# A change to a kernel

A Trainium2 kernel in raw Bass. Each change is traced through the code before it is run; then its result is given, and at the end why.

## The inputs

From the reference program:

~~~python
kernel_name = 'mk_seq_preln_d1_jaxref_r4_3d0f44'
_drawn_inputs = setup_inputs
def setup_inputs(seed: int=0):
    np.random.seed(seed)
    _w = jnp.asarray
    def _L0_attn_setup():
        import jax, jax.numpy as jnp
        import numpy as np
        HIDDEN = 1024
        NUM_HEADS = 32
        HEAD_DIM = HIDDEN // NUM_HEADS
        def _fp8_roundtrip(x):
            return x.astype(jnp.float8_e4m3fn).astype(jnp.float32)
        key = jax.random.key(seed)
        ks = jax.random.split(key, 10)
        B, S = (2, 1024)
        hidden_states = jax.random.normal(ks[0], (B, S, HIDDEN), dtype=jnp.float32)
        scale = 0.02
        def lin(kw, kb):
            w = jax.random.normal(kw, (HIDDEN, HIDDEN), dtype=jnp.float32) * scale
            b = jax.random.normal(kb, (HIDDEN,), dtype=jnp.float32) * scale
            return (w, b)
        wq, bq = lin(ks[1], ks[2])
        wk, bk = lin(ks[3], ks[4])
        wv, bv = lin(ks[5], ks[6])
        wl, bl = lin(ks[7], ks[8])
        wq, bq = (_fp8_roundtrip(wq), _fp8_roundtrip(bq))
        wk, bk = (_fp8_roundtrip(wk), _fp8_roundtrip(bk))
        wv, bv = (_fp8_roundtrip(wv), _fp8_roundtrip(bv))
        return {'hidden_states': hidden_states, 'wq': wq, 'bq': bq, 'wk': wk, 'bk': bk, 'wv': wv, 'bv': bv, 'wl': wl, 'bl': bl}
    _L0_attn_in = _L0_attn_setup()
    def _L0_ffn_setup():
        import jax, jax.numpy as jnp
        import numpy as np
        B, S, D_IN, D_OUT = (2, 512, 1024, 1024)
        E, K, R = (8, 2, 16)
        SCALING = 32.0 / 16.0
        key = jax.random.key(seed)
        ks = jax.random.split(key, 6)
        x = jax.random.normal(ks[0], (B, S, D_IN), dtype=jnp.float32)
        gate_w = jax.random.normal(ks[1], (E, D_IN), dtype=jnp.float32) * 0.02
        base_w = jax.random.normal(ks[2], (D_OUT, D_IN), dtype=jnp.float32) * 0.02
        base_b = jax.random.normal(ks[3], (D_OUT,), dtype=jnp.float32) * 0.02
        lora_A = jax.random.normal(ks[4], (E, R, D_IN), dtype=jnp.float32) * 0.02
        lora_B = jax.random.normal(ks[5], (E, D_OUT, R), dtype=jnp.float32) * 0.02
        return {'x': x, 'gate_w': gate_w, 'base_w': base_w, 'base_b': base_b, 'lora_A': lora_A, 'lora_B': lora_B}
    _L0_ffn_in = _L0_ffn_setup()
    _d = {'L0_attn_hidden_states': _L0_attn_in['hidden_states'], 'L0_attn_wq': _L0_attn_in['wq'], 'L0_attn_bq': _L0_attn_in['bq'], 'L0_attn_wk': _L0_attn_in['wk'], 'L0_attn_bk': _L0_attn_in['bk'], 'L0_attn_wv': _L0_attn_in['wv'], 'L0_attn_bv': _L0_attn_in['bv'], 'L0_attn_wl': _L0_attn_in['wl'], 'L0_attn_bl': _L0_attn_in['bl'], 'L0_ffn_gate_w': _L0_ffn_in['gate_w'], 'L0_ffn_base_w': _L0_ffn_in['base_w'], 'L0_ffn_base_b': _L0_ffn_in['base_b'], 'L0_ffn_lora_A': _L0_ffn_in['lora_A'], 'L0_ffn_lora_B': _L0_ffn_in['lora_B']}
    _x0 = _d['L0_attn_hidden_states']
    _d['L0_attn_hidden_states'] = jax.random.normal(jax.random.fold_in(jax.random.key(seed), 1), (2, 2048, 1024), dtype=_x0.dtype)
    del _x0
    return _d
def setup_inputs(seed=0):
    import zlib
    import numpy as np
    out = dict(_drawn_inputs(seed))
    spreads = {}
    factors = {'L0_attn_bq': 31.796, 'L0_attn_bk': 25.72, 'L0_attn_bv': 8.0, 'L0_ffn_base_b': 3.589}
    for name, (base, spread) in spreads.items():
        noise = np.random.default_rng([zlib.crc32(name.encode()), seed]).standard_normal(out[name].shape)
        drawn = base * np.exp(spread * noise) if base else spread * noise
        out[name] = jnp.asarray(drawn.astype(out[name].dtype))
    for name, factor in factors.items():
        out[name] = (out[name] * factor).astype(out[name].dtype)
    return out
~~~

## The kernel

This version passes the check below. Parts that the changes do not touch are left out, as marked.

~~~python
from contextlib import ExitStack
import concourse.bass as bass
from concourse import mybir
P = 128
QD = 32
NQ = P // QD
HID = 1024
HEADS = 32
HD = HID // HEADS
assert HD == QD and HEADS == QD
KC = HID // P
HALF = 512
NB = HID // HALF
EXPERTS = 8
RANK = 16
ER = EXPERTS * RANK
AG = ER + EXPERTS
LORA_SCALING = 32.0 / 16.0
LN_EPS = 1e-5
X_SCALE_EXP = 8
W_SCALE_EXP = 14
SCORE_SCALE = 1.0 / float(HD) ** 0.5
ALU = mybir.AluOpType
ACT = mybir.ActivationFunctionType
AX = mybir.AxisListType
F32 = mybir.dt.float32
F16 = mybir.dt.float16
I32 = mybir.dt.int32
# ... lines 29 to 34 stand in the diff
        def sb(name, shape, dt=F32):
            return ctx.enter_context(nc.sbuf_tensor(name, shape, dt))
        def ps(name, shape, dt=F32):
# ... lines 38 to 45 stand in the diff
        bias = {g: sb(f"bias_{g}", [P, HID]) for g in GROUPS}
        ident = sb("ident", [P, P])
        expert_no = sb("expert_no", [P, EXPERTS])
# ... lines 49 to 55 stand in the diff
        w_clamped = sb("w_clamped", [P, NG])
        w_exp = sb("w_exp", [P, NG], I32)
        w_scale_bits = sb("w_scale_bits", [P, NG], I32)
        w_undo_bits = sb("w_undo_bits", [P, NG], I32)
        w_scale = w_scale_bits[:, :].bitcast(F32)
        w_undo = w_undo_bits[:, :].bitcast(F32)
        lora_scale0 = sb("lora_scale0", [P, 1])
        lora_scale = sb("lora_scale", [P, 1])
        block_diag_len = QD * P
        work = sb("work", [P, block_diag_len + 9 * HID])
        at = [0]
        def carve(n):
# ... lines 68 to 75 stand in the diff
        soft = carve(HID)
        pt = carve(HID)
        assert at[0] == KC * HID
        ld = carve(HID)
        xn = carve(HID)
# ... lines 81 to 89 stand in the diff
        turned3 = turned.rearrange("p (t c) -> p t c", t=QD)
        x_hi = sb("x_hi", [P, KC, P], F16)
        x_lo = sb("x_lo", [P, KC, P], F16)
        x2_hi = sb("x2_hi", [P, KC, P], F16)
        x2_lo = sb("x2_lo", [P, KC, P], F16)
        low = sb("low", [P, ER])
        low_t = sb("low_t", [P, P])
        stats = sb("stats", [P, 2, 2, 6])
        mv = sb("mv", [P, 2, 2])
# ... lines 99 to 104 left out
        logits = sb("logits", [P, EXPERTS])
# ... lines 106 to 108 left out
        gap = sb("gap", [P, 1])
        e2 = sb("e2", [P, 1])
        e_sum = sb("e_sum", [P, 1])
        w1 = sb("w1", [P, 1])
        w2 = sb("w2", [P, 1])
        hot1 = sb("hot1", [P, EXPERTS])
        hot2 = sb("hot2", [P, EXPERTS])
        w_full = sb("w_full", [P, EXPERTS])
        acc = [ps(f"acc{i}", [P, HALF]) for i in range(3)]
# ... lines 118 to 124 stand in the diff
        consts_set = sem("consts_set")
        sum_chunk = sem("sum_chunk")
        max_part = sem("max_part")
        max_all = sem("max_all")
        scale_step = sem("scale_step")
        scale_ready = sem("scale_ready")
# ... lines 131 to 136 stand in the diff
        flag_ready = sem("flag_ready")
        w_lo_done = sem("w_lo_done")
        diag_zero = sem("diag_zero")
        lora_scaled = sem("lora_scaled")
        ld_loaded = sem("ld_loaded")
        res_loaded = sem("res_loaded")
        y_stored = sem("y_stored")
        mv1 = sem("mv1")
        var1 = sem("var1")
        root1 = sem("root1")
        rstd1 = sem("rstd1")
        xn1_ready = sem("xn1_ready")
# ... lines 149 to 151 left out
        k_acc = sem("k_acc")
        q_acc = sem("q_acc")
        v_acc = sem("v_acc")
        k_biased = sem("k_biased")
        q_biased = sem("q_biased")
        v_biased = sem("v_biased")
# ... lines 158 to 179 left out
        x2t_done = sem("x2t_done")
# ... lines 181 to 187 left out
        no_ready = sem("no_ready")
        e_summed = sem("e_summed")
        w1_ready = sem("w1_ready")
        w2_ready = sem("w2_ready")
        hots_ready = sem("hots_ready")
        full_ready = sem("full_ready")
        low_ready = sem("low_ready")
        low_turned = sem("low_turned")
        lowt_ready = sem("lowt_ready")
# ... lines 197 to 202 stand in the diff
            return ap[bass.ds(t * P, P), :]
        def pipeline(eng, step, tail):
            step(0, prev=False, nxt=True)
            with eng.Fori(1, T - 1) as t:
                step(t, prev=True, nxt=True)
            step(T - 1, prev=True, nxt=False)
            tail(T)
# ... lines 210 to 229 stand in the diff
                sp.wait_ge(base_free, 2 * p + 4)
                sp.dma_start(rows(out, p), y).then_inc(y_stored, 16)
            def step(t, prev, nxt):
                if prev and nxt:
                    sp.wait_ge(xn1_ready, t + 1)
                    sp.dma_start(ld, rows(x, t + 1)).then_inc(ld_loaded, 16)
                if prev:
                    sp.wait_ge(x1_ready, t)
                    sp.dma_start(res, rows(x, t)).then_inc(res_loaded, 16)
                    store(t - 1)
            pipeline(sp, step, lambda t: store(t - 1))
            sp.wait_ge(y_stored, 16 * (T + 1))
        @block.gpsimd
        def _(pool):
            def root(t, i, mv_ready, var_ready, root_ready, rstd_ready):
                pool.wait_ge(mv_ready, t + 1)
                nc.gpsimd.tensor_tensor(var[:, i:i + 1], mv[:, i, 1:2], eps[:, :], ALU.add).then_inc(var_ready, 1)
                pool.wait_ge(var_ready, t + 1)
                nc.gpsimd.tensor_tensor(root_var[:, i:i + 1], var[:, i:i + 1], pow_half[:, :],
                                        ALU.pow).then_inc(root_ready, 1)
                pool.wait_ge(root_ready, t + 1)
                nc.gpsimd.tensor_tensor(rstd[:, i:i + 1], root_var[:, i:i + 1], x_scale[:, :],
                                        ALU.mult).then_inc(rstd_ready, 1)
            nc.gpsimd.memset(ident[:, :], 0.0).then_inc(ident_zero, 1)
            pool.wait_ge(ident_zero, 1)
            nc.gpsimd.affine_select(out=ident[:, :], in_=ident[:, :], compare_op=ALU.not_equal, fill=1.0, base=0,
                                    pattern=[[-1, P]], channel_multiplier=1).then_inc(consts_set, 1)
            for e in range(EXPERTS):
                nc.gpsimd.memset(expert_no[:, e:e + 1], float(e)).then_inc(consts_set, 1)
            nc.gpsimd.memset(eps[:, :], LN_EPS).then_inc(consts_set, 1)
            nc.gpsimd.memset(pow_half[:, :], -0.5).then_inc(consts_set, 1)
            nc.gpsimd.memset(x_scale[:, :], 2.0 ** X_SCALE_EXP).then_inc(consts_set, 1)
# ... lines 262 to 271 stand in the diff
            def base_bias(p):
# ... lines 273 to 279 stand in the diff
            def step(t, prev, nxt):
                if nxt:
                    pool.wait_ge(xn1_ready, t + 1)
                    root(t + 1, 0, mv1, var1, root1, rstd1)
                if prev:
                    norm2(t - 1)
                pool.drain()
                pool.wait_ge(diag_zero, 1)
                pool.wait_ge(qt_ready, t + 1)
                if prev:
                    pool.wait_ge(ctx_acc, t)
                spread(qdiag_ready)
                if prev:
                    base_bias(t - 1)
                else:
                    pool.wait_ge(lo_flagged, 1)
                    nc.gpsimd.partition_all_reduce(lo_flag_all[:, :], lo_flag[:, :], P, RMAX).then_inc(lo_reduced, 1)
                pool.drain()
                pool.wait_ge(diag_zero, 1)
                pool.wait_ge(vt_ready, t + 1)
                pool.wait_ge(scored, t + 1)
                spread(vdiag_ready)
            def tail(t):
                norm2(t - 1)
                base_bias(t - 1)
# ... lines 305 to 318 stand in the diff
                    act.wait_ge(done, 2 * t + h + 1)
                    c = KC // 2
                    nc.scalar.copy(dst[:, h * c:(h + 1) * c, :],
# ... lines 322 to 334 stand in the diff
                nc.scalar.activation(e2[:, :], gap[:, :], ACT.Exp).then_inc(e2_ready, 1)
            def low_copy(p):
                act.wait_ge(low_turned, p + 1)
                nc.scalar.copy(low_t[:, :], low_ps[:, 0:P]).then_inc(lowt_ready, 1)
            def step(t, prev, nxt):
                act.wait_ge(qt_ready, t + 1)
# ... lines 341 to 346 stand in the diff
                if nxt:
                    act.wait_ge(v_acc, 2 * t + 2)
                    rows_hi(t + 1, x_hi, xt_done, xhi_ready)
                if prev:
                    low_copy(t - 1)
                act.wait_ge(shifted, t + 1)
                nc.scalar.activation(soft, soft, ACT.Exp, scale=SCORE_SCALE).then_inc(exped, 1)
                act.wait_ge(vt_ready, t + 1)
                act.wait_ge(scored, t + 1)
                spread(vdiag_ready)
            def tail(t):
                rows_hi(t - 1, x2_hi, x2t_done, x2hi_ready)
                gate_exp(t - 1)
                low_copy(t - 1)
            pipeline(act, step, tail)
        @block.vector
# ... lines 363 to 369 stand in the diff
                dve.wait_ge(max_all, j + 1)
                nc.vector.tensor_scalar(w_clamped[:, j:j + 1], w_max[:, j:j + 1], 2.0 ** -90, None,
                                        ALU.max).then_inc(scale_step, 1)
                dve.wait_ge(scale_step, 2 * j + 1)
                nc.vector.tensor_single_scalar(w_exp[:, j:j + 1], w_clamped[:, j:j + 1].bitcast(I32), 0x7F800000,
                                               ALU.bitwise_and).then_inc(scale_step, 1)
                dve.wait_ge(scale_step, 2 * j + 2)
                nc.vector.tensor_scalar(w_scale_bits[:, j:j + 1], w_exp[:, j:j + 1], -1.0,
                                        float((W_SCALE_EXP + 254) << 23), ALU.mult, ALU.add).then_inc(scale_ready, 1)
                nc.vector.tensor_scalar(w_undo_bits[:, j:j + 1], w_exp[:, j:j + 1],
# ... lines 380 to 417 stand in the diff
            def ln_stats(i, src, mean_ready):
                for h in range(2):
                    nc.vector.bn_stats(stats[:, i, h, :], src[:, h * HALF:(h + 1) * HALF])
                dve.drain()
                nc.vector.bn_aggr(mv[:, i, :], stats[:, i, :, :].rearrange("p a b -> p (a b)")).then_inc(mean_ready, 1)
            def normalise(t, i, src, rstd_ready, ready):
                dve.wait_ge(rstd_ready, t + 1)
                nc.vector.tensor_scalar(xn, src, mv[:, i, 0:1], rstd[:, i:i + 1], ALU.subtract,
                                        ALU.mult).then_inc(ready, 1)
            def rows_lo(t, dst, hi, hi_ready, ready):
                c = KC // 2
                for h in range(2):
                    dve.wait_ge(hi_ready, 2 * t + h + 1)
                    nc.vector.tensor_tensor(dst[:, h * c:(h + 1) * c, :],
                                            turn_ps[:, h * HALF:(h + 1) * HALF].rearrange("p (k n) -> p k n", k=c),
                                            hi[:, h * c:(h + 1) * c, :], ALU.subtract).then_inc(ready, 1)
            def add_bias(t, n, g, j, bank, acc_done, biased):
                dve.wait_ge(acc_done, 2 * t + n + 1)
                s = slice(n * HALF, (n + 1) * HALF)
                nc.vector.scalar_tensor_tensor(out=ev[:, s], in0=acc[bank][:, :], scalar=w_undo[:, j:j + 1],
                                               in1=bias[g][:, s], op0=ALU.mult, op1=ALU.add).then_inc(biased, 1)
            ev_heads = ev.rearrange("p (h d) -> p h d", h=HEADS)
            dve.wait_ge(ld_loaded, 16)
# ... lines 441 to 453 stand in the diff
                dve.wait_ge(best_ready, p + 1)
                nc.vector.tensor_tensor(gap[:, :], best[:, 1:2], best[:, 0:1], ALU.subtract).then_inc(gap_ready, 1)
                nc.vector.max_index(best_at[:, :], best[:, :], logits[:, :]).then_inc(best_found, 1)
                dve.wait_ge(best_found, p + 1)
                nc.vector.tensor_copy(best_no[:, :], best_at[:, :]).then_inc(no_ready, 1)
                dve.wait_ge(e2_ready, p + 1)
                nc.vector.tensor_scalar(e_sum[:, :], e2[:, :], 1.0, None, ALU.add).then_inc(e_summed, 1)
                dve.wait_ge(e_summed, p + 1)
                nc.vector.reciprocal(w1[:, :], e_sum[:, :]).then_inc(w1_ready, 1)
                dve.wait_ge(w1_ready, p + 1)
                nc.vector.tensor_tensor(w2[:, :], e2[:, :], w1[:, :], ALU.mult).then_inc(w2_ready, 1)
                dve.wait_ge(no_ready, p + 1)
                nc.vector.tensor_scalar(hot1[:, :], expert_no[:, :], best_no[:, 0:1], w1[:, 0:1], ALU.is_equal,
                                        ALU.mult).then_inc(hots_ready, 1)
                dve.wait_ge(w2_ready, p + 1)
                nc.vector.tensor_scalar(hot2[:, :], expert_no[:, :], best_no[:, 1:2], w2[:, 0:1], ALU.is_equal,
                                        ALU.mult).then_inc(hots_ready, 1)
                dve.wait_ge(hots_ready, 2 * p + 2)
                nc.vector.tensor_tensor(w_full[:, :], hot1[:, :], hot2[:, :], ALU.add).then_inc(full_ready, 1)
                dve.wait_ge(full_ready, p + 1)
                nc.vector.scalar_tensor_tensor(
                    out=low[:, :].rearrange("p (e r) -> p e r", e=EXPERTS),
                    in0=acc[0][:, 0:ER].rearrange("p (e r) -> p e r", e=EXPERTS), scalar=lora_scale[:, 0:1],
                    in1=w_full[:, :].unsqueeze(2).to_broadcast([P, EXPERTS, RANK]),
                    op0=ALU.mult, op1=ALU.mult).then_inc(low_ready, 1)
            def finish(p, n):
                s = slice(n * HALF, (n + 1) * HALF)
# ... lines 481 to 487 stand in the diff
                nc.vector.transpose(ev_heads, attn_ps[:, :].rearrange("p (t h) -> p h t", t=QD)
                                    ).then_inc(ctx_turned, 1)
                dve.wait_ge(ctx_turned, p + 1)
                dve.wait_ge(res_loaded, 16 * (p + 1))
                dve.wait_ge(base_free, 2 * p + 2)
                nc.vector.tensor_tensor(x1, ev, res, ALU.add).then_inc(x1_ready, 1)
                dve.wait_ge(x1_ready, p + 1)
            def norm2(p):
# ... lines 496 to 506 stand in the diff
                nc.vector.transpose(kt.rearrange("p (t h) -> p h t", t=QD), ev_heads).then_inc(kt_ready, 1)
                dve.wait_ge(kt_ready, t + 1)
# ... lines 509 to 519 stand in the diff
                nc.vector.transpose(turned.rearrange("p (t h) -> p h t", t=QD), ev_heads).then_inc(qt_ready, 1)
# ... lines 521 to 537 stand in the diff
                                    ev.rearrange("p (h d) -> p d h", h=HEADS)).then_inc(vt_ready, 1)
                dve.wait_ge(vt_ready, t + 1)
                if prev:
                    gating(t - 1)
                if nxt:
                    dve.wait_ge(v_acc, 2 * t + 2)
                    rows_lo(t + 1, x_lo, x_hi, xhi_ready, xlo_ready)
                if not prev:
                    flag_low_parts()
                dve.wait_ge(scored, t + 1)
                scores = attn_ps[:, :].rearrange("p (t c) -> p t c", t=QD)
                s3 = soft.rearrange("p (t c) -> p t c", t=QD)
                nc.vector.tensor_reduce(top[:, :], scores, AX.X, ALU.max).then_inc(top_ready, 1)
# ... lines 551 to 558 stand in the diff
                nc.vector.reciprocal(inv[:, :], den[:, :]).then_inc(inv_ready, 1)
# ... lines 560 to 565 stand in the diff
                nc.vector.transpose(pt, soft).then_inc(pt_ready, 1)
                if prev:
                    finish(t - 1, 1)
                else:
                    publish_flag()
                dve.wait_ge(pt_ready, t + 1)
            def tail(t):
                attention_end(t - 1)
                ln_stats(1, x1, mv2)
                norm2(t - 1)
                rows_lo(t - 1, x2_lo, x2_hi, x2hi_ready, x2lo_ready)
                gating(t - 1)
                dve.wait_ge(y_stored, 16 * t)
                finish(t - 1, 0)
                finish(t - 1, 1)
            pipeline(dve, step, tail)
        @block.tensor
        def _(pe):
            pe.wait_ge(consts_set, EXPERTS + 4)
            def turn_rows(t, xn_ready, done):
                pe.wait_ge(xn_ready, t + 1)
                for k in range(KC):
                    mm = nc.tensor.transpose(turn_ps[:, k * P:(k + 1) * P], xn[:, k * P:(k + 1) * P], ident[:, :])
                    if k % (KC // 2) == KC // 2 - 1:
                        mm.then_inc(done, 1)
            def attend_one(moving, i):
                return nc.tensor.matmul(attn_ps[:, i * QD:(i + 1) * QD], diag[:, i, :],
                                        moving[:, i * QD:(i + 1) * QD], start=True, stop=True)
            def project(t, g, n, bank, done, any_low, moving=None, first=0, attended=None):
                cols = slice(n * HALF, (n + 1) * HALF)
                dst = acc[bank][:, :]
                for k in range(KC):
                    nc.tensor.matmul(dst, x_hi[:, k, :], w_hi[g][:, k, cols], start=(k == 0), stop=False)
                    if moving is not None:
                        attend_one(moving, first + k)
                if any_low is None:
                    for k in range(KC):
                        nc.tensor.matmul(dst, x_hi[:, k, :], w_lo[g][:, k, cols], start=False, stop=False)
                else:
                    with pe.If(any_low > 0):
                        for k in range(KC):
                            nc.tensor.matmul(dst, x_hi[:, k, :], w_lo[g][:, k, cols], start=False, stop=False)
                for k in range(KC):
                    mm = nc.tensor.matmul(dst, x_lo[:, k, :], w_hi[g][:, k, cols], start=False, stop=(k == KC - 1))
                    if k == KC - 1:
                        mm.then_inc(done, 1)
                    if moving is not None:
# ... lines 613 to 618 stand in the diff
                dst = acc[0][:, 0:AG]
                for k in range(KC):
                    nc.tensor.matmul(dst, x2_hi[:, k, :], ag_hi[:, k, :], start=(k == 0), stop=False)
                    nc.tensor.matmul(dst, x2_hi[:, k, :], ag_lo[:, k, :], start=False, stop=False)
                    mm = nc.tensor.matmul(dst, x2_lo[:, k, :], ag_hi[:, k, :], start=False, stop=(k == KC - 1))
                mm.then_inc(ag_acc, 1)
            def turn_low(p):
                pe.wait_ge(low_ready, p + 1)
                nc.tensor.transpose(low_ps[:, 0:P], low[:, :], ident[:, :]).then_inc(low_turned, 1)
            def dense(n, moving=None, tokens=range(0)):
                cols = slice(n * HALF, (n + 1) * HALF)
                dst = acc[1 + n][:, :]
                parts = ((x2_hi, w_hi["base"]), (x2_hi, w_lo["base"]), (x2_lo, w_hi["base"]))
# ... lines 632 to 639 left out
            def dense_lora(p):
                pe.wait_ge(lowt_ready, p + 1)
                for n in range(NB):
                    nc.tensor.matmul(acc[1 + n][:, :], low_t[:, :], lora_up[:, n * HALF:(n + 1) * HALF],
                                     start=False, stop=True).then_inc(base_acc, 1)
            def context_ready(p):
                pe.wait_ge(vdiag_ready, NQ * (p + 1))
                pe.wait_ge(pt_ready, p + 1)
            turn_rows(0, xn1_ready, xt_done)
            any_low = [None]
            def step(t, prev, nxt):
# ... lines 651 to 657 stand in the diff
                if prev:
                    pe.wait_ge(base_free, 2 * t - 1)
                    context_ready(t - 1)
                project(t, "k", 1, 1, k_acc, any_low[0], moving=pt if prev else None)
# ... lines 662 to 679 stand in the diff
                if nxt:
                    if prev:
                        pe.wait_ge(x2lo_ready, 2 * t)
                    turn_rows(t + 1, xn1_ready, xt_done)
                pe.wait_ge(kt_ready, t + 1)
                pe.wait_ge(qdiag_ready, NQ * (t + 1))
                if prev:
                    pe.wait_ge(ctx_turned, t)
                    pe.wait_ge(v_biased, 2 * t + 1)
                    dense(0, kt, range(3 * KC))
                    turn_low(t - 1)
                    pe.wait_ge(v_biased, 2 * t + 2)
                    dense(1, kt, range(3 * KC, QD))
                    dense_lora(t - 1)
                else:
# ... lines 695 to 700 stand in the diff
                context_ready(t - 1)
                for i in range(QD):
                    small = attend_one(pt, i)
                small.then_inc(ctx_acc, 1)
                turn_rows(t - 1, xn2_ready, x2t_done)
                pe.wait_ge(low_ready, t - 1)
                experts(t - 1)
                pe.wait_ge(base_free, 2 * t)
# ... lines 709 to 713 left out
def kernel(**inputs):
# ... lines 715 to 720 left out
    B, S, D = x.shape
    arrays = {
# ... lines 723 to 725 left out
        "agT_dram": np.concatenate([get("L0_ffn_lora_A").reshape(ER, D).T, get("L0_ffn_gate_w").T], axis=1),
        "lora_b_dram": get("L0_ffn_lora_B").transpose(0, 2, 1).reshape(ER, D),
# ... lines 728 to 731 left out
    args = [nc.dram_tensor(n, a.shape, mybir.dt.from_np(a.dtype), kind="ExternalInput").ap()
# ... lines 733 to 737 left out
~~~

## The check

Each version is built for the chip and then run in the instruction-level simulator with its race detector on. The run must end, and the outputs must be finite and agree with the reference within bounds. A version can fail by a data race, a semaphore race, a deadlock, NaN or inf, wrong values, a read of memory that it has not written, or a refusal by the build. The simulator fills memory that was never written with NaN and refuses most reads of bytes that still belong to an earlier tile. The race detector takes semaphore waits and drains, with what follows from them, as order. Queue order serves between TensorE's matmuls and transposes, except in the row-tile case below; on another engine it does not order a compute instruction's write after an earlier compute instruction's read, whatever the distance. It also counts as data races, when nothing orders them, two engines on one PSUM bank and 32-partition quadrant, reads included; two matmuls from different row tiles of one tiling mode into one bank and quadrant; and two Pool instructions in which different Q7 cores both read or both write the same 16 partitions, the cores being counted from each operand's start partition. A wait on an engine's compute instruction covers its earlier compute instructions. Most reads of SBUF or PSUM bytes last written under another tensor's name are refused, padding included.

## Change 1, to the kernel above

~~~diff
--- before.py
+++ after.py
@@ -29,6 +29,8 @@
 U32 = mybir.dt.uint32
 RMAX = bass.bass_isa.ReduceOp.max
 GROUPS = ("k", "q", "v", "base")
+MATRICES = ("k", "ag", "q", "v", "base")
+K_, AG_, Q_, V_, BASE_ = range(len(MATRICES))
 def block_kernel(nc, x, wT, agT, lora_b, biases, out):
     T = x.shape[0] // P
     with ExitStack() as ctx:
@@ -38,8 +40,12 @@
             return ctx.enter_context(nc.psum_tensor(name, shape, dt))
         def sem(name):
             return ctx.enter_context(nc.semaphore(name))
-        w_hi = {g: sb(f"w_hi_{g}", [P, KC, HID], F16) for g in GROUPS}
-        w_lo = {g: sb(f"w_lo_{g}", [P, KC, HID], F16) for g in GROUPS}
+        w_hi = {g: sb(f"w_hi_{g}", [P, KC, HID], F16) for g in ("k", "q")}
+        w_lo = {g: sb(f"w_lo_{g}", [P, KC, HID], F16) for g in ("k", "q")}
+        v_parts = sb("v_parts", [P, 2, KC, HID], F16)
+        base_parts = sb("base_parts", [P, KC, 2, HID], F16)
+        w_hi["v"], w_lo["v"] = v_parts[:, 0, :, :], v_parts[:, 1, :, :]
+        w_hi["base"], w_lo["base"] = base_parts[:, :, 0, :], base_parts[:, :, 1, :]
         ag_hi = sb("ag_hi", [P, KC, AG], F16)
         ag_lo = sb("ag_lo", [P, KC, AG], F16)
         lora_up = sb("lora_up", [P, HID])
@@ -49,7 +55,7 @@
         eps = sb("eps", [P, 1])
         pow_half = sb("pow_half", [P, 1])
         x_scale = sb("x_scale", [P, 1])
-        NG = len(GROUPS) + 1
+        NG = len(MATRICES)
         w_chunk_sum = sb("w_chunk_sum", [P, NG, KC])
         w_part_max = sb("w_part_max", [P, NG])
         w_max = sb("w_max", [P, NG])
@@ -68,8 +74,6 @@
             at[0] += n
             return work[:, at[0] - n:at[0]]
         stage = work[:, 0:KC * HID].rearrange("p (k n) -> p k n", k=KC)
-        ag_stage = work[:, 0:KC * AG].rearrange("p (k n) -> p k n", k=KC)
-        AG_CHUNKS = -(-KC * AG // HID)
         diag = carve(block_diag_len).rearrange("p (t c) -> p t c", t=QD)
         res = carve(HID)
         x1 = carve(HID)
@@ -81,9 +85,21 @@
         ev = carve(HID)
         kt = carve(HID)
         turned = carve(HID)
+        ag_stage = work[:, at[0] - 2 * HID:at[0] - 2 * HID + KC * AG].rearrange("p (k n) -> p k n", k=KC)
+        assert KC * AG <= 2 * HID
+        q_stage = v_parts[:, :, :, :].rearrange("p a k n -> p (a k n)").bitcast(F32).rearrange(
+            "p (k n) -> p k n", k=KC)
+        base_slots = base_parts[:, :, :, :].rearrange("p k a n -> p (k a n)").bitcast(F32).rearrange(
+            "p (k n) -> p k n", k=KC)
+        HK = KC // 2
+        staged = {"k": [stage[:, k, :] for k in range(KC)],
+                  "ag": [ag_stage[:, k, :] for k in range(KC)],
+                  "q": [q_stage[:, k, :] for k in range(KC)],
+                  "v": [stage[:, k, :] for k in range(KC)],
+                  "base": [base_slots[:, HK + k, :] if k < HK else stage[:, k, :] for k in range(KC)]}
+        order = {g: [*range(KC)] if g in ("ag", "base") else [*range(HK, KC), *range(HK)] for g in MATRICES}
         y = kt
-        lo_bits = sb("lo_bits", [P, 3])
-        lo_float = sb("lo_float", [P, 1])
+        lo_top = sb("lo_top", [P, 1])
         lo_flag = sb("lo_flag", [P, 1])
         lo_flag_all = sb("lo_flag_all", [P, 1])
         lo_flag_int = sb("lo_flag_int", [P, 1], I32)
@@ -118,7 +134,7 @@
         turn_ps = ps("turn_ps", [P, HID])
         attn_ps = ps("attn_ps", [P, HID])
         low_ps = ps("low_ps", [P, HALF])
-        w_loaded = [sem(f"w_loaded{k}") for k in range(KC)]
+        w_loaded = {g: [sem(f"w_{g}_loaded{k}") for k in range(KC)] for g in GROUPS}
         ag_loaded = sem("ag_loaded")
         const_loaded = sem("const_loaded")
         ident_zero = sem("ident_zero")
@@ -131,6 +147,7 @@
         undo_ready = sem("undo_ready")
         w_hi_act = sem("w_hi_act")
         w_hi_dve = sem("w_hi_dve")
+        lo_squared = sem("lo_squared")
         lo_step = sem("lo_step")
         lo_flagged = sem("lo_flagged")
         lo_reduced = sem("lo_reduced")
@@ -197,6 +214,7 @@
         base_acc = sem("base_acc")
         base_free = sem("base_free")
         block = ctx.enter_context(nc.Block())
+        ACT_QUADRANTS, POOL_QUADRANTS = (0, 1, 2), (3,)
         ACT_HI = 5
         n_split = NG * KC
         def rows(ap, t):
@@ -210,20 +228,24 @@
         @block.sync
         def _(sp):
             sp.dma_start(ld, rows(x, 0)).then_inc(ld_loaded, 16)
-            for j in range(len(GROUPS)):
-                for k in range(KC):
-                    if j:
-                        sp.wait_ge(w_lo_done, (j - 1) * KC + k + 1)
-                    sp.dma_start(stage[:, k, :], wT[j, k * P:(k + 1) * P, :]).then_inc(w_loaded[k], 16)
-                if j == 0:
-                    for b, g in enumerate(GROUPS):
-                        sp.dma_start(bias[g][:, :], biases[b:b + 1, :].to_broadcast([P, HID])).then_inc(
-                            const_loaded, 16)
-                    sp.dma_start(lora_up[:, :], lora_b).then_inc(const_loaded, 16)
-                    sp.wait_ge(xn1_ready, 1)
-                    sp.dma_start(ld, rows(x, 1)).then_inc(ld_loaded, 16)
-            sp.wait_ge(w_lo_done, (len(GROUPS) - 1) * KC + AG_CHUNKS)
+            def load(g):
+                src = wT[GROUPS.index(g)]
+                for k in order[g]:
+                    if g == "v":
+                        sp.wait_ge(w_lo_done, order["k"].index(k) + 1)
+                    elif g == "base" and k >= HK:
+                        sp.wait_ge(w_lo_done, V_ * KC + order["v"].index(k) + 1)
+                    sp.dma_start(staged[g][k], src[k * P:(k + 1) * P, :]).then_inc(w_loaded[g][k], 16)
+            load("k")
             sp.dma_start(ag_stage, agT.rearrange("(k p) n -> p k n", p=P)).then_inc(ag_loaded, 16)
+            load("q")
+            for b, g in enumerate(GROUPS):
+                sp.dma_start(bias[g][:, :], biases[b:b + 1, :].to_broadcast([P, HID])).then_inc(const_loaded, 16)
+            sp.dma_start(lora_up[:, :], lora_b).then_inc(const_loaded, 16)
+            sp.wait_ge(xn1_ready, 1)
+            sp.dma_start(ld, rows(x, 1)).then_inc(ld_loaded, 16)
+            load("v")
+            load("base")
             sp.wait_ge(w_lo_done, n_split)
             sp.dma_start(res, rows(x, 0)).then_inc(res_loaded, 16)
             def store(p):
@@ -262,10 +284,12 @@
             pool.wait_ge(consts_set, EXPERTS + 4)
             root(0, 0, mv1, var1, root1, rstd1)
             for j in range(NG):
+                if j == BASE_:
+                    pool.wait_ge(w_lo_done, BASE_ * KC)
+                    nc.gpsimd.memset(diag, 0.0).then_inc(diag_zero, 1)
+                    pool.drain()
                 pool.wait_ge(max_part, j + 1)
                 nc.gpsimd.partition_all_reduce(w_max[:, j:j + 1], w_part_max[:, j:j + 1], P, RMAX).then_inc(max_all, 1)
-            pool.wait_ge(w_lo_done, n_split)
-            nc.gpsimd.memset(diag, 0.0).then_inc(diag_zero, 1)
             pool.wait_ge(const_loaded, 16 * (len(GROUPS) + 1))
             def norm2(p):
                 root(p, 1, mv2, var2, root2, rstd2)
@@ -273,7 +297,7 @@
                 pool.wait_ge(xn2_ready, p + 1)
                 nc.gpsimd.tensor_tensor(x1, x1, bias["base"][:, :], ALU.add).then_inc(x1_biased, 1)
             def spread(ready):
-                for g in (2, 3):
+                for g in POOL_QUADRANTS:
                     s = slice(g * QD, (g + 1) * QD)
                     nc.gpsimd.tensor_copy(diag[s, :, s], turned3[s, :, :]).then_inc(ready, 1)
                     pool.drain()
@@ -305,14 +329,26 @@
             pipeline(pool, step, tail)
         @block.scalar
         def _(act):
-            def prepare(j, staged, hi, loaded, count):
-                for k in range(KC):
-                    act.wait_ge(loaded[k], count)
-                    nc.scalar.activation(hi[:, k, :], staged[:, k, :], ACT.Abs,
+            magnitudes = [part[:, :, :].rearrange("p k n -> p (k n)") for part in (x2_hi, x2_lo)]
+            def sums(g):
+                j = MATRICES.index(g)
+                for i, k in enumerate(order[g]):
+                    if g == "ag":
+                        act.wait_ge(ag_loaded, 16)
+                    else:
+                        act.wait_ge(w_loaded[g][k], 16)
+                    n = j * KC + i
+                    if n >= 2:
+                        act.wait_ge(sum_chunk, n - 1)
+                    nc.scalar.activation(magnitudes[n % 2][:, 0:staged[g][k].shape[-1]], staged[g][k], ACT.Abs,
                                          accum_out=w_chunk_sum[:, j, k:k + 1]).then_inc(sum_chunk, 1)
+            def high_parts(g, hi):
+                j = MATRICES.index(g)
                 act.wait_ge(scale_ready, j + 1)
-                for k in range(ACT_HI):
-                    nc.scalar.activation(hi[:, k, :], staged[:, k, :], ACT.Copy,
+                for k in order[g][:ACT_HI]:
+                    if g == "base" and k >= HK:
+                        act.wait_ge(w_lo_done, BASE_ * KC + k - HK + 1)
+                    nc.scalar.activation(hi[:, k, :], staged[g][k], ACT.Copy,
                                          scale=w_scale[:, j:j + 1]).then_inc(w_hi_act, 1)
             def rows_hi(t, dst, done, ready):
                 for h in range(2):
@@ -322,13 +358,14 @@
                                    turn_ps[:, h * HALF:(h + 1) * HALF].rearrange("p (k n) -> p k n", k=c)
                                    ).then_inc(ready, 1)
             def spread(ready):
-                for g in (0, 1):
+                for g in ACT_QUADRANTS:
                     s = slice(g * QD, (g + 1) * QD)
                     nc.scalar.copy(diag[s, :, s], turned3[s, :, :]).then_inc(ready, 1)
             rows_hi(0, x_hi, xt_done, xhi_ready)
-            for j, g in enumerate(GROUPS):
-                prepare(j, stage, w_hi[g], w_loaded, 16 * (j + 1))
-            prepare(NG - 1, ag_stage, ag_hi, [ag_loaded] * KC, 16)
+            for g in ("k", "ag", "q", "v"):
+                sums(g)
+                high_parts(g, ag_hi if g == "ag" else w_hi[g])
+            sums("base")
             act.wait_ge(diag_zero, 1)
             def gate_exp(p):
                 act.wait_ge(gap_ready, p + 1)
@@ -341,6 +378,8 @@
                 if prev:
                     act.wait_ge(ctx_acc, t)
                 spread(qdiag_ready)
+                if not prev:
+                    high_parts("base", w_hi["base"])
                 if prev:
                     rows_hi(t - 1, x2_hi, x2t_done, x2hi_ready)
                     gate_exp(t - 1)
@@ -363,7 +402,8 @@
         def _(dve):
             nc.vector.memset(low[:, :], 0.0).then_inc(base_free, 2)
             nc.vector.memset(logits[:, :], 0.0).then_inc(y_stored, 16)
-            def prepare(j, staged, hi, lo):
+            def prepare(g, hi, lo):
+                j = MATRICES.index(g)
                 dve.wait_ge(sum_chunk, KC * (j + 1))
                 nc.vector.tensor_reduce(w_part_max[:, j:j + 1], w_chunk_sum[:, j, :], AX.X,
                                         ALU.max).then_inc(max_part, 1)
@@ -380,38 +420,33 @@
                                         float((W_SCALE_EXP + X_SCALE_EXP) << 23), None, ALU.subtract
                                         ).then_inc(undo_ready, 1)
                 dve.wait_ge(scale_ready, j + 1)
-                for k in range(ACT_HI, KC):
-                    nc.vector.tensor_scalar(hi[:, k, :], staged[:, k, :], w_scale[:, j:j + 1], None,
-                                            ALU.mult).then_inc(w_hi_dve, 1)
-                for k in range(KC):
-                    if k < ACT_HI:
-                        dve.wait_ge(w_hi_act, j * ACT_HI + k + 1)
+                if g == "v":
+                    dve.wait_ge(w_lo_done, V_ * KC)
+                for i, k in enumerate(order[g]):
+                    if g == "base" and k >= HK:
+                        dve.wait_ge(w_lo_done, BASE_ * KC + k - HK + 1)
+                    if i < ACT_HI:
+                        dve.wait_ge(w_hi_act, j * ACT_HI + i + 1)
                     else:
-                        dve.wait_ge(w_hi_dve, j * (KC - ACT_HI) + k - ACT_HI + 1)
-                    nc.vector.scalar_tensor_tensor(out=lo[:, k, :], in0=staged[:, k, :],
+                        nc.vector.tensor_scalar(hi[:, k, :], staged[g][k], w_scale[:, j:j + 1], None,
+                                                ALU.mult).then_inc(w_hi_dve, 1)
+                        dve.wait_ge(w_hi_dve, j * (KC - ACT_HI) + i - ACT_HI + 1)
+                    nc.vector.scalar_tensor_tensor(out=lo[:, k, :], in0=staged[g][k],
                                                    scalar=w_scale[:, j:j + 1], in1=hi[:, k, :], op0=ALU.mult,
                                                    op1=ALU.subtract).then_inc(w_lo_done, 1)
-            def prepare_group(g):
-                j = GROUPS.index(g)
-                prepare(j, stage, w_hi[g], w_lo[g])
-            def prepare_experts():
-                prepare(NG - 1, ag_stage, ag_hi, ag_lo)
-                dve.wait_ge(undo_ready, NG)
-                nc.vector.tensor_tensor(lora_scale0[:, :], w_undo[:, NG - 1:NG], w_scale[:, NG - 2:NG - 1],
+            def lora_scaling():
+                nc.vector.tensor_tensor(lora_scale0[:, :], w_undo[:, AG_:AG_ + 1], w_scale[:, BASE_:BASE_ + 1],
                                         ALU.mult).then_inc(lora_scaled, 1)
                 dve.wait_ge(lora_scaled, 1)
                 nc.vector.tensor_scalar(lora_scale[:, :], lora_scale0[:, :], 2.0 ** X_SCALE_EXP * LORA_SCALING,
                                         None, ALU.mult).then_inc(lora_scaled, 1)
                 dve.wait_ge(lora_scaled, 2)
             def flag_low_parts():
-                for j, g in enumerate(("k", "q", "v")):
-                    nc.vector.tensor_reduce(lo_bits[:, j:j + 1],
-                                            w_lo[g][:, :, :].rearrange("p k n -> p (k n)").bitcast(I32), AX.X,
-                                            ALU.max, apply_absolute_value=True).then_inc(lo_step, 1)
-                dve.wait_ge(lo_step, 3)
-                nc.vector.tensor_reduce(lo_float[:, :], lo_bits[:, :], AX.X, ALU.max).then_inc(lo_step, 1)
-                dve.wait_ge(lo_step, 4)
-                nc.vector.tensor_scalar(lo_flag[:, :], lo_float[:, :], 0.0, None, ALU.not_equal).then_inc(lo_flagged, 1)
+                dve.wait_ge(lo_squared, 1)
+                nc.vector.tensor_reduce(lo_top[:, :], low_ps[:, 0:P], AX.X, ALU.max,
+                                        apply_absolute_value=True).then_inc(lo_step, 1)
+                dve.wait_ge(lo_step, 1)
+                nc.vector.tensor_scalar(lo_flag[:, :], lo_top[:, :], 0.0, None, ALU.not_equal).then_inc(lo_flagged, 1)
             def publish_flag():
                 dve.wait_ge(lo_reduced, 1)
                 nc.vector.tensor_copy(lo_flag_int[:, :], lo_flag_all[:, :]).then_inc(flag_ready, 1)
@@ -441,13 +476,14 @@
             ln_stats(0, ld, mv1)
             normalise(0, 0, ld, rstd1, xn1_ready)
             rows_lo(0, x_lo, x_hi, xhi_ready, xlo_ready)
-            prepare_group("k")
-            prepare_group("q")
+            prepare("k", w_hi["k"], w_lo["k"])
+            prepare("ag", ag_hi, ag_lo)
+            prepare("q", w_hi["q"], w_lo["q"])
             dve.wait_ge(const_loaded, 16 * (len(GROUPS) + 1))
             dve.wait_ge(consts_set, EXPERTS + 4)
             def gating(p):
                 dve.wait_ge(ag_acc, p + 1)
-                nc.vector.tensor_scalar(logits[:, :], acc[0][:, ER:AG], w_undo[:, NG - 1:NG], None,
+                nc.vector.tensor_scalar(logits[:, :], acc[0][:, ER:AG], w_undo[:, AG_:AG_ + 1], None,
                                         ALU.mult)
                 dve.drain()
                 nc.vector.max(best[:, :], logits[:, :]).then_inc(best_ready, 1)
@@ -481,7 +517,7 @@
                 if n == 0:
                     dve.wait_ge(x1_biased, p + 1)
                 dve.wait_ge(base_acc, 2 * p + n + 1)
-                nc.vector.scalar_tensor_tensor(out=y[:, s], in0=acc[1 + n][:, :], scalar=w_undo[:, NG - 2:NG - 1],
+                nc.vector.scalar_tensor_tensor(out=y[:, s], in0=acc[1 + n][:, :], scalar=w_undo[:, BASE_:BASE_ + 1],
                                                in1=x1[:, s], op0=ALU.mult, op1=ALU.add).then_inc(base_free, 1)
             def attention_end(p):
                 dve.wait_ge(ctx_acc, p + 1)
@@ -496,11 +532,11 @@
                 dve.wait_ge(xt_done, 2 * p + 2)
                 normalise(p, 1, x1, rstd2, xn2_ready)
             def step(t, prev, nxt):
-                add_bias(t, 0, "k", 0, 0, k_acc, k_biased)
+                add_bias(t, 0, "k", K_, 0, k_acc, k_biased)
                 if nxt:
                     dve.wait_ge(ld_loaded, 16 * (t + 2))
                     ln_stats(0, ld, mv1)
-                add_bias(t, 1, "k", 0, 1, k_acc, k_biased)
+                add_bias(t, 1, "k", K_, 1, k_acc, k_biased)
                 dve.wait_ge(k_biased, 2 * t + 2)
                 if prev:
                     dve.wait_ge(y_stored, 16 * t)
@@ -509,11 +545,11 @@
                 if prev:
                     attention_end(t - 1)
                 else:
-                    prepare_group("v")
-                add_bias(t, 0, "q", 1, 2, q_acc, q_biased)
+                    prepare("v", w_hi["v"], w_lo["v"])
+                add_bias(t, 0, "q", Q_, 2, q_acc, q_biased)
                 if prev:
                     ln_stats(1, x1, mv2)
-                add_bias(t, 1, "q", 1, 0, q_acc, q_biased)
+                add_bias(t, 1, "q", Q_, 0, q_acc, q_biased)
                 dve.wait_ge(q_biased, 2 * t + 2)
                 if prev:
                     dve.wait_ge(vdiag_ready, NQ * t)
@@ -521,17 +557,18 @@
                 if prev:
                     norm2(t - 1)
                 else:
-                    prepare_group("base")
-                    prepare_experts()
+                    normalise(1, 0, ld, rstd1, xn1_ready)
+                    prepare("base", w_hi["base"], w_lo["base"])
+                    dve.wait_ge(undo_ready, NG)
+                    lora_scaling()
                 dve.wait_ge(qt_ready, t + 1)
-                add_bias(t, 0, "v", 2, 1, v_acc, v_biased)
+                add_bias(t, 0, "v", V_, 1, v_acc, v_biased)
                 if prev:
                     rows_lo(t - 1, x2_lo, x2_hi, x2hi_ready, x2lo_ready)
-                if nxt:
-                    if prev:
-                        dve.wait_ge(x2t_done, 2 * t)
+                if prev and nxt:
+                    dve.wait_ge(x2t_done, 2 * t)
                     normalise(t + 1, 0, ld, rstd1, xn1_ready)
-                add_bias(t, 1, "v", 2, 2, v_acc, v_biased)
+                add_bias(t, 1, "v", V_, 2, v_acc, v_biased)
                 dve.wait_ge(v_biased, 2 * t + 2)
                 dve.wait_ge(qdiag_ready, NQ * (t + 1))
                 nc.vector.transpose(turned.rearrange("p (t d) -> p d t", t=QD),
@@ -551,8 +588,6 @@
                 dve.wait_ge(top_ready, t + 1)
                 nc.vector.tensor_tensor(s3, scores, top[:, :].unsqueeze(2).to_broadcast([P, QD, QD]),
                                         ALU.subtract).then_inc(shifted, 1)
-                if prev:
-                    finish(t - 1, 0)
                 dve.wait_ge(exped, t + 1)
                 nc.vector.tensor_reduce(den[:, :], s3, AX.X, ALU.add).then_inc(den_ready, 1)
                 dve.wait_ge(den_ready, t + 1)
@@ -560,6 +595,8 @@
                 dve.wait_ge(inv_ready, t + 1)
                 nc.vector.tensor_tensor(s3, s3, inv[:, :].unsqueeze(2).to_broadcast([P, QD, QD]),
                                         ALU.mult).then_inc(prob_ready, 1)
+                if prev:
+                    finish(t - 1, 0)
                 dve.wait_ge(prob_ready, t + 1)
                 if prev:
                     dve.wait_ge(ctx_acc, t)
@@ -613,6 +650,14 @@
                         small = attend_one(moving, first + KC + k)
                 if attended is not None:
                     small.then_inc(attended, 1)
+            def square_low_parts(g):
+                for k in range(KC):
+                    for c in range(HID // P):
+                        part = w_lo[g][:, k, c * P:(c + 1) * P]
+                        mm = nc.tensor.matmul(low_ps[:, 0:P], part, part, start=(g == "k" and k == 0 and c == 0),
+                                              stop=(g == "v" and k == KC - 1 and c == HID // P - 1))
+                if g == "v":
+                    mm.then_inc(lo_squared, 1)
             def experts(p):
                 pe.wait_ge(x2hi_ready, 2 * p + 2)
                 pe.wait_ge(x2lo_ready, 2 * p + 2)
@@ -651,7 +696,7 @@
                 pe.wait_ge(xhi_ready, 2 * t + 2)
                 pe.wait_ge(xlo_ready, 2 * t + 2)
                 if not prev:
-                    pe.wait_ge(w_lo_done, KC)
+                    pe.wait_ge(w_lo_done, (K_ + 1) * KC)
                 else:
                     pe.wait_ge(q_biased, 2 * t)
                 project(t, "k", 0, 0, k_acc, any_low[0])
@@ -662,18 +707,23 @@
                 if prev:
                     pe.wait_ge(base_free, 2 * t)
                 else:
-                    pe.wait_ge(w_lo_done, 2 * KC)
+                    pe.wait_ge(w_lo_done, (Q_ + 1) * KC)
                 project(t, "q", 0, 2, q_acc, any_low[0], moving=pt if prev else None, first=2 * KC,
                         attended=ctx_acc if prev else None)
                 pe.wait_ge(k_biased, 2 * t + 2)
                 project(t, "q", 1, 0, q_acc, any_low[0])
                 if not prev:
-                    pe.wait_ge(w_lo_done, 3 * KC)
+                    square_low_parts("k")
+                    square_low_parts("q")
+                if not prev:
+                    pe.wait_ge(w_lo_done, (V_ + 1) * KC)
                 project(t, "v", 0, 1, v_acc, any_low[0])
                 if prev:
                     turn_rows(t - 1, xn2_ready, x2t_done)
                 pe.wait_ge(q_biased, 2 * t + 1)
                 project(t, "v", 1, 2, v_acc, any_low[0])
+                if not prev:
+                    square_low_parts("v")
                 if prev:
                     pe.wait_ge(q_biased, 2 * t + 2)
                     experts(t - 1)
@@ -695,6 +745,7 @@
                     for i in range(QD):
                         small = attend_one(kt, i)
                     small.then_inc(scored, 1)
+                    pe.wait_ge(w_lo_done, n_split)
                     pe.wait_ge(flag_ready, 1)
                     any_low[0] = pe.value_load(lo_flag_int[0:1, 0:1], min_val=0, max_val=1)
             def tail(t):
~~~

### Trace

1. Hunks in order.
 - `MATRICES`, index names: k 0, ag 1, q 2, v 3, base 4.
 - `v_parts`, `base_parts` replace four weight tensors.
 - `ag_stage` moves to the end of `work`; `q_stage`, `base_slots`, `staged` and `order` are new.
 - `lo_top` replaces `lo_bits` and `lo_float`.
 - `w_loaded` becomes 32 semaphores; `lo_squared` is new.
 - Sync: load order k, ag, q, biases, `lora_up`, x row 1, v, base.
 - Pool: the `diag` memset moves into the reduce loop at `j == BASE_`; `spread` keeps quadrant 3.
 - Scalar: `sums`, `high_parts`; base high parts move into step 0; `spread` has three quadrants.
 - Vector: `prepare` follows `order`; ag is early; the flag comes from `low_ps`; `normalise(1, ...)` moves ahead of `prepare("base", ...)`; `finish(t - 1, 0)` moves.
 - Tensor: `square_low_parts` into `low_ps`, new `w_lo_done` counts, a wait before `value_load`.

2. Space and layout. `work` is 13 HID floats: diag 0 to 4, res 4, x1 5, soft 6, pt 7, ld 8, xn 9, ev 10, kt 11, turned 12. The weight parts keep the same bytes and the small tensors shrink, so no total is needed. `ag_stage` begins at 11 HID and takes 8 × 136 = 1088 floats, that is kt and 64 floats of turned. Its DMA is the first write there.

3. Can the `kt` transpose overwrite `ag_stage` while something still reads it? Vector reaches it after `dve.wait_ge(k_biased, 2 * t + 2)`, on its own instructions issued after `prepare("ag", ...)`. That covers its ag reads. Scalar's ag reads were covered by the `w_hi_act` and `sum_chunk` waits inside that prepare. Ordered.

4. Does `q_stage` collide with the v parts? q chunk k lies on fp16 blocks 2k and 2k+1 of `v_parts`. Vector waits `w_lo_done` ≥ 24 before writing v. Scalar waits `scale_ready` ≥ 4, an increment by a Vector instruction issued after all q low parts, which themselves waited on Scalar's q high parts. Both writers are ordered, and every name is `v_parts`.

5. The base slots. Base k = 0..3 is staged in slots 4..7, which are the bytes of hi and lo 4..7. Writing hi[4] needs `w_lo_done` ≥ 32 + 1, the low part of chunk 0; hi[7] needs 36. Scalar takes k = 0..4 and Vector 5..7, both with that wait. Base k = 4 is staged in `stage[:, 4, :]` and its DMA waits for 24 + 0 + 1 = 25, v's low part of chunk 4. k = 7 waits for 28. These are consistent.

6. Load v over k's stage: chunk 4 waits for `w_lo_done` ≥ 1, chunk 0 for ≥ 5, chunk 3 for ≥ 8, matching `order["k"]`. Counts: `w_hi_act` j·5 + i + 1 and `w_hi_dve` j·3 + i − 4 agree with both issue orders.

7. Scratch `magnitudes`: item n waits for `sum_chunk` ≥ n − 1, so item n − 2 has completed before its buffer is reused. Widths are 1024 or 136 of 1024 fp16 elements. This holds for n = 2, 20 and 39.

8. New matmul operands: `part` is [128, 128] fp16 in SBUF, output 128 fp32 columns of `low_ps`, start only on the first k block. Waits for 24 and then 32 precede the reads of k, q and v. `low_ps` has no other user before the flag reduce in step 0. The operands are legal.

9. Semaphores grow by 25. The printed declarations stay under the 256 hardware semaphores the Trainium skill gives in its overview, of which some are reserved.

10. Pool's program, all printed: `root(0, 0, mv1, ...)`, then five trips of the loop.
 - j = 0..3 wait for `max_part` ≥ 1..4.
 - j = 4 waits for `w_lo_done` ≥ 32, runs memset and drain, then `pool.wait_ge(max_part, j + 1)` with value 5.
 - Only afterwards come `const_loaded` and `step(0)`, whose first act is `root(t + 1, 0, mv1, var1, root1, rstd1)`, raising `rstd1` to 2.

11. Who raises `max_part` to 5? `prepare` alone increments it, once per matrix. k, ag and q run before the pipeline and v runs in step 0 before the q bias, giving 4. The fifth is in `prepare("base", ...)`.

12. What stands before that call in Vector's step 0? The branch reads `normalise(1, 0, ld, rstd1, xn1_ready)` and then `prepare("base", w_hi["base"], w_lo["base"])`. `normalise` starts with `dve.wait_ge(rstd_ready, t + 1)`, here `rstd1` ≥ 2.

13. Can `rstd1` be 2 by then? `root(0)` gives 1. The second increment is `root(1)` in Pool's step 0, since `norm2` uses root2 and rstd2. Pool is held at `max_part` ≥ 5 until Vector passes `normalise(1)`. Vector waits for Pool's `root(1)` and Pool waits for Vector's base `prepare`: a cycle. In the old order, both base and expert prepares preceded the `normalise(t + 1, ...)` call, so Pool could leave its loop first.

14. Does another path break it? `max_part` and `rstd1` have no other incrementer in the printed code, and the left-out lines in this region are declarations. Both waits use constants of the first trip and do not depend on timing. Vector does reach the wait: `prepare("v", ...)` needs `sum_chunk` 32, which Scalar gives after the v loads; k_acc and q_acc come from Tensor with `w_lo_done` 8 and 24; the q transpose precedes the branch.

15. What do the rest do meanwhile? Scalar finishes `sums("base")`, passes `diag_zero` (memset done once v's 32 is reached) and `qt_ready`, spreads q, and holds in `high_parts("base", ...)` at `scale_ready` ≥ 5. Tensor projects v, squares, and holds at `turn_rows(1)` for `xn1_ready` ≥ 2. Sync holds at `w_lo_done` ≥ 40. Nothing frees the pair.

16. Could a race be met before the stop? Scalar's q spread writes `diag` after `diag_zero` and reads `turned` after `qt_ready`. The second `ld` DMA follows `xn1_ready` ≥ 1, and `ln_stats` waits for 32 on `ld_loaded`. None is seen, and no operand looks refusable.

17. Weighing: the staging overlaps are all closed by waits, while the Vector and Pool cycle in step 0 is certain on every schedule. The forecast is a hang, with Vector waiting for `rstd1` ≥ 2 and Pool for `max_part` ≥ 5.

Verdict before the run: it deadlocks (chance of passing: 2 in 100).

### Result

The version deadlocked.

~~~text
DeadlockException: Deadlock detected!
simulate(): machine quiescent with 35 timeline(s) still parked — deadlock:
  core 0 I-106: parked on SemWait { wait: SyncWait { sync_type: semaphore, id: 149, ant_name: Some("w_lo_done"), wait_mode: sem_ge_imm, wait_value: Some(40), wait_reg: None }, receive_overhead_ns: 0 }
  core 0 I-1378: parked on SemWait { wait: SyncWait { sync_type: semaphore, id: 159, ant_name: Some("xn1_ready"), wait_mode: sem_ge_imm, wait_value: Some(2), wait_reg: None }, receive_overhead_ns: 29 }
  core 0 I-190: parked on SemWait { wait: SyncWait { sync_type: semaphore, id: 137, ant_name: Some("max_part"), wait_mode: sem_ge_imm, wait_value: Some(5), wait_reg: None }, receive_overhead_ns: 35 }
[cut]
~~~

## Trying a fix

Step 13 found this cycle. The message confirms Pool at `max_part` ≥ 5, Tensor at `xn1_ready` ≥ 2 and Sync at `w_lo_done` ≥ 40; its list is cut before Vector. Pool must raise `rstd1` to 2 before the fifth reduce, which keeps the early `normalise(1, ...)`.

~~~diff
--- before.py
+++ after.py
@@ -286,4 +286,6 @@
             for j in range(NG):
                 if j == BASE_:
+                    pool.wait_ge(xn1_ready, 1)
+                    root(1, 0, mv1, var1, root1, rstd1)
                     pool.wait_ge(w_lo_done, BASE_ * KC)
                     nc.gpsimd.memset(diag, 0.0).then_inc(diag_zero, 1)
@@ -303,5 +305,5 @@
                     pool.drain()
             def step(t, prev, nxt):
-                if nxt:
+                if prev and nxt:
                     pool.wait_ge(xn1_ready, t + 1)
                     root(t + 1, 0, mv1, var1, root1, rstd1)
~~~

The second root now needs only `xn1_ready` 1 and `mv1` 2, both raised before Vector's v prepare ends, so `rstd1` reaches 2 without `max_part` 5. The guard `prev and nxt` leaves one root per row. The kept `xn1_ready` wait orders the overwrite of `rstd` after its read. The remaining risk is a fault that the hang hid, in the base slots, the squared low parts or the moved `finish`; the counts recounted there agree, so a pass is likely. Chance of passing: 84 in 100.

The patched version passed the check.

The run confirms that the patched version ends, with outputs in bounds and no race reported; it was not run on a chip. The patch cures the fault, keeps the early `normalise(1, ...)` and gives up nothing of the change. Moving that call behind `prepare("base", ...)` would also break the cycle, but would take that part back. Neither hunk was tested alone.

## Why change 1 failed

The deciding rule comes from the code: each semaphore's next increment lies behind the other engine's wait. The kernel before the change prepared base and the experts ahead of the `normalise` for row 1, so Pool could leave its loop first. The Trainium skill's page on debugging hangs lists unsatisfiable waits as a cause, so a chip would hang too (not run).

The trace in hindsight. Steps 10 to 13 decided it, and they hold. Step 15's predictions for Sync (`w_lo_done` ≥ 40) and Tensor (`xn1_ready` ≥ 2) match the message. Its Scalar wait on `scale_ready` ≥ 5 is not in the part shown.

Step 14 says "the left-out lines in this region are declarations", which rests on lines not printed. The hang itself, with Pool parked at `max_part` ≥ 5, bears out its conclusion that no other path breaks the cycle, and the repair, which makes the version pass, fits it. The patched version leaves the staging overlaps of steps 3 to 7 as they were, so its pass settles them for the simulator's check.

To carry over. When a wait is moved ahead of a block on one engine, list what that block signals and check that the engine supplying the moved wait does not need one of those signals first, directly or through another engine. Do this by hand for the first trip, where one-time setup loops still run.
